# A change to a kernel

A Trainium2 kernel in Tile for eight cores. Each change is traced through the code before it is run; then its result is given, and at the end why.

## The inputs

From the reference program:

~~~python
kernel_name = 'mk_seq_preln_d1_jaxref_r2_cea20f'
~~~

The reference program's inputs, by name, type and shape, before any split over the cores:

~~~text
L0_attn_x: bfloat16 [4, 2048, 512]
L0_attn_ocr_context: bfloat16 [4, 1024, 512]
L0_attn_Wq: bfloat16 [512, 512]
L0_attn_bq: bfloat16 [512]
L0_attn_Wk: bfloat16 [512, 512]
L0_attn_bk: bfloat16 [512]
L0_attn_Wv: bfloat16 [512, 512]
L0_attn_bv: bfloat16 [512]
L0_attn_Wo: bfloat16 [512, 512]
L0_attn_bo: bfloat16 [512]
L0_attn_ocr_bias: bfloat16 [512]
L0_ffn_weight: bfloat16 [512, 512]
L0_ffn_bias: bfloat16 [512]
~~~

## The kernel

This version passes the check below.

~~~python
import math
from collections import deque
from contextlib import ExitStack
import ml_dtypes
import numpy as np
import concourse.bass as bass
from concourse import mybir
BF = mybir.dt.bfloat16
F32 = mybir.dt.float32
I32 = mybir.dt.int32
AF = mybir.ActivationFunctionType
ALU = mybir.AluOpType
AX = mybir.AxisListType
PSUM = bass.MemoryType.PSUM
D = 512
SCALE = 1.0 / math.sqrt(32.0)
BAND = 0.1
EPS = 1e-5
SAFE = (60.0 / SCALE) ** 2
def input_shard_spec():
    return {}
def _band_table():
    m = np.ones((128, 132), np.float32)
    for k in range(128):
        m[k, k:k + 5] = math.exp(BAND)
    return m.astype(ml_dtypes.bfloat16)
def _select_table():
    m = np.zeros((128, 32), np.float32)
    for f in range(128):
        m[f, 8 * (f // 32):8 * (f // 32) + 8] = 1.0
    return m.astype(ml_dtypes.bfloat16)
def _shift_table():
    m = np.zeros((128, 132), np.float32)
    for q in range(128):
        m[q, q:q + 5] = BAND / SCALE
    return m
def _edge_table():
    t = np.ones((8, 128, 4), np.float32)
    e = math.exp(BAND)
    for r in range(8):
        if r % 2 == 0:
            t[r, 0, 0] = t[r, 0, 1] = t[r, 1, 1] = e
        else:
            t[r, 126, 2] = t[r, 127, 2] = t[r, 127, 3] = e
    return t.reshape(1024, 4).astype(ml_dtypes.bfloat16)
def kernel(tc, ins, outs):
    nc = tc.nc
    out = outs[0][:].flatten_outer_dims()
    xf = ins["L0_attn_x"][:].flatten_outer_dims()
    pid = nc.partition_id()
    other = (pid // 2) * 2048 + (1 - pid % 2) * 1024
    ident_d = nc.inline_tensor(np.eye(128, dtype=ml_dtypes.bfloat16), name="ident_c")
    band_d = nc.inline_tensor(_band_table(), name="band_c")
    edge_d = nc.inline_tensor(_edge_table(), name="edge_c")
    sel_d = nc.inline_tensor(_select_table(), name="sel_c")
    shift_d = nc.inline_tensor(_shift_table(), name="shift_c")
    ENG = mybir.EngineType
    outer = ExitStack()
    cp = outer.enter_context(tc.tile_pool(name="const", bufs=1))
    big = outer.enter_context(tc.tile_pool(name="big", bufs=1))
    with ExitStack() as st:
        wk = st.enter_context(tc.tile_pool(name="work", bufs=2))
        ep = st.enter_context(tc.tile_pool(name="exp", bufs=5))
        gp = st.enter_context(tc.tile_pool(name="gather", bufs=2))
        sps = st.enter_context(tc.tile_pool(name="sps", bufs=3, space=PSUM))
        ops = st.enter_context(tc.tile_pool(name="ops", bufs=1, space=PSUM))
        mps = st.enter_context(tc.tile_pool(name="mps", bufs=1, space=PSUM))
        xt = {}
        def load_x(t, eng):
            x_t = big.tile([128, 2, D], BF, name=f"x{t}")
            off = pid * 1024 + t * 128 if t < 8 else other + (t - 8) * 128
            eng.dma_start(out=x_t[:], in_=xf[bass.ds(off, 256), :].rearrange("(j p) f -> p j f", p=128))
            xt[t], xt[t + 1] = x_t[:, 0, :], x_t[:, 1, :]
        wrow = {}
        def load_w(nm, a, eng):
            w = wk.tile([128, D], BF, name="wraw", bufs=4)
            src = ins["L0_ffn_weight" if nm == "f" else f"L0_attn_W{nm}"]
            eng.dma_start(out=w[:], in_=src[a * 128:(a + 1) * 128, :])
            wrow[nm, a] = w
        def col(nm, key):
            b = cp.tile([128, 4], BF, name=nm)
            nc.scalar.dma_start(out=b[:], in_=ins[key][:].rearrange("(g p) -> p g", p=128))
            return b
        def rowb(nm, key):
            b = cp.tile([128, D], BF, name=nm)
            nc.sync.dma_start(out=b[:], in_=ins[key][:].partition_broadcast(128))
            return b
        WT = {nm: big.tile([128, 4, D], BF, name=f"WT{nm}") for nm in "kqvof"}
        hT = big.tile([128, 4, 2048], BF, name="hT")
        KT = big.tile([128, 4, 2048], BF, name="KT")
        QT = big.tile([128, 4, 1024], BF, name="QT")
        V = big.tile([128, 16, D], BF, name="V")
        OT = big.tile([128, 4, 1024], BF, name="OT")
        acc = [big.tile([128, 2, 256], F32, name=f"acc{c}") for c in range(4)]
        ident = cp.tile([128, 128], BF, name="ident")
        band = cp.tile([128, 132], BF, name="band")
        edge = cp.tile([128, 4], BF, name="edge")
        load_x(0, nc.sync)
        nc.scalar.dma_start(out=ident[:], in_=ident_d[:, :])
        for nm in "kqv":
            load_w(nm, 0, nc.scalar)
        bk = col("bk", "L0_attn_bk")
        bq = col("bq", "L0_attn_bq")
        ob = col("ob", "L0_attn_ocr_bias")
        load_x(2, nc.sync)
        sel = cp.tile([128, 32], BF, name="sel")
        nc.scalar.dma_start(out=sel[:], in_=sel_d[:, :])
        bv = rowb("bv", "L0_attn_bv")
        nc.sync.dma_start(out=band[:], in_=band_d[:, :])
        nc.sync.dma_start(out=edge[:], in_=edge_d[bass.ds(pid * 128, 128), :])
        for t in range(4, 16, 2):
            load_x(t, nc.sync)
        bo = rowb("bo", "L0_attn_bo")
        fb = rowb("fb", "L0_ffn_bias")
        for nm in "qkvo":
            lo = 0 if nm == "o" else 128
            for i in range(4):
                nc.sync.dma_start_transpose(out=WT[nm][:, i, lo:], in_=ins[f"L0_attn_W{nm}"][lo:, i * 128:(i + 1) * 128])
        for a in range(4):
            load_w("f", a, nc.sync)
        zero = cp.tile([128, D], BF, name="zero")
        nc.vector.memset(zero[:], 0.0)
        ones = cp.tile([128, 32], BF, name="ones")
        nc.vector.memset(ones[:], 1.0)
        mhalf = cp.tile([128, 2], F32, name="mhalf")
        nc.vector.memset(mhalf[:], -0.5)
        bqf = cp.tile([128, 4], F32, name="bqf")
        bkf = cp.tile([128, 4], F32, name="bkf")
        def misc(shape, dt, pro=False):
            if pro:
                return sps.tile(shape, dt, name="pm", tag="S")
            return mps.tile(shape, dt, name="mm", tag="m")
        def copy(dst, src, eng):
            (nc.scalar.copy if eng == "a" else nc.vector.tensor_copy)(dst, src)
        def transpose4(src, dst, eng="v", pro=False):
            ps = misc([128, 4, 128], BF, pro)
            for i in range(4):
                nc.tensor.transpose(ps[:, i, :], src[:, i * 128:(i + 1) * 128], ident[:])
            copy(dst, ps[:], eng)
        def wt_block(nm, a, eng="v", src=None, pro=False):
            transpose4(wrow[nm, a] if src is None else src, WT[nm][:, :, a * 128:(a + 1) * 128], eng, pro)
        def stats(srcs, tag):
            n = len(srcs)
            mv = wk.tile([128, n, 2], F32, name="mv" + tag, bufs=3)
            for j, src in enumerate(srcs):
                s6 = wk.tile([128, 6], F32, name="s6" + tag, bufs=3)
                nc.vector.bn_stats(s6[:], src)
                nc.vector.bn_aggr(mv[:, j, :], s6[:])
            rs = wk.tile([128, n], F32, name="rs" + tag, bufs=3)
            nc.gpsimd.tensor_scalar(rs[:], mv[:, :, 1], EPS, None, op0=ALU.add)
            nc.gpsimd.tensor_tensor(rs[:], rs[:], mhalf[:, :n], op=ALU.pow)
            return mv, rs
        hs = {}
        lnst = {}
        def lns(p):
            lnst[p] = stats([xt[2 * p], xt[2 * p + 1]], "a")
        def lns1(p):
            lns(p)
        def lnh(p):
            mv, rs = lnst.pop(p)
            h = wk.tile([128, 2, D], BF, name="h", bufs=3)
            for j in range(2):
                nc.vector.tensor_scalar(h[:, j, :], xt[2 * p + j], mv[:, j, 0:1], rs[:, j:j + 1], op0=ALU.subtract, op1=ALU.mult)
            hs[p] = h
        def lnT(p, eng="v"):
            h = hs.pop(p)
            ps = misc([128, 4, 256], BF, True)
            for j in range(2):
                for i in range(4):
                    nc.tensor.transpose(ps[:, i, j * 128:(j + 1) * 128], h[:, j, i * 128:(i + 1) * 128], ident[:])
            copy(hT[:, :, p * 256:(p + 1) * 256], ps[:], eng)
        cur = {}
        def mm4(ps, lhsT, rhs, start, stop):
            for j in range(4):
                nc.tensor.matmul(ps[32 * j:32 * j + 32], lhsT[:, 32 * j:32 * j + 32], rhs, start=start, stop=stop,
                                 skip_group_check=True)
        def mm_T(ps, nm, g, lo, n, rng=range(4)):
            for i in rng:
                mm4(ps, WT[nm][:, i, g * 128:(g + 1) * 128], hT[:, i, lo:lo + n], i == 0, i == 3)
        def evac_T(ps, nm, g, lo, n, eng="v"):
            dst, bias = (QT, bqf) if nm == "q" else (KT, bkf)
            if eng == "a":
                nc.scalar.activation(dst[:, g, lo:lo + n], ps, AF.Identity, bias=bias[:, g:g + 1])
            else:
                nc.vector.tensor_scalar(dst[:, g, lo:lo + n], ps, bias[:, g:g + 1], None, op0=ALU.add)
        def mm_V(ps, g, tiles):
            for j, t in enumerate(tiles):
                for i in range(4):
                    mm4(ps[:, j, :], hT[:, i, t * 128:(t + 1) * 128], WT["v"][:, i, g * 128:(g + 1) * 128], i == 0, i == 3)
        def evac_V(ps, g, t0, n):
            nc.vector.tensor_tensor(V[:, t0:t0 + n, g * 128:(g + 1) * 128], ps,
                                    bv[:, g * 128:(g + 1) * 128].unsqueeze(1).to_broadcast([128, n, 128]), op=ALU.add)
        def proj_T(nm, g, lo, n, part):
            if part == 0:
                cur[nm] = misc([128, 512], F32)
            mm_T(cur[nm][:], nm, g, lo, n, (0, 1) if part == 0 else (2, 3))
            if part:
                evac_T(cur[nm][:], nm, g, lo, n)
        def proj_V(g, t0, n, part):
            if part == 0:
                cur["v"] = misc([128, 4, 128], F32)
            mm_V(cur["v"][:, 2 * part:2 * part + 2], g, range(t0 + 2 * part, t0 + 2 * part + 2))
            if part:
                evac_V(cur["v"][:], g, t0, n)
        def kq(p, ea="v", eb="v"):
            ps = misc([128, 2, 256], F32)
            for j, nm in enumerate("kq"):
                mm_T(ps[:, j, :], nm, 0, p * 256, 256)
            evac_T(ps[:, 0, :], "k", 0, p * 256, 256, ea)
            evac_T(ps[:, 1, :], "q", 0, p * 256, 256, eb)
        def vp(p):
            ps = misc([128, 2, 128], F32)
            mm_V(ps, 0, [2 * p, 2 * p + 1])
            evac_V(ps[:], 0, 2 * p, 2)
        def kp_(p):
            ps = misc([128, 256], F32)
            mm_T(ps[:], "k", 0, p * 256, 256)
            evac_T(ps[:], "k", 0, p * 256, 256)
        units = []
        done = {}
        def visit(g, q0, qn, kts, mode=""):
            nk = 512 // qn
            for i in range(0, len(kts), nk):
                units.append((g, q0, qn, kts[i:i + nk], i == 0, i + nk >= len(kts), mode))
        def kpairs(a, b):
            return list(range(2 * a, 2 * b))
        visit(0, 0, 256, kpairs(0, 2), "A")
        visit(0, 256, 256, kpairs(0, 3), "A")
        visit(0, 512, 256, kpairs(0, 4), "A")
        visit(0, 768, 256, kpairs(0, 4), "A")
        visit(0, 0, 256, kpairs(2, 8), "B")
        visit(0, 256, 256, kpairs(3, 8), "B")
        visit(0, 512, 256, kpairs(4, 8), "B")
        visit(0, 768, 256, kpairs(4, 8), "B")
        ALL = list(range(16))
        for c, g in [(0, 1), (1, 1), (2, 1), (0, 2), (1, 2), (0, 3), (1, 3), (2, 2), (2, 3)]:
            visit(g, c * 256, 256, ALL)
            if g == 3:
                done[len(units) - 1] = [2 * c, 2 * c + 1]
        for t in (6, 7):
            for g in (1, 2, 3):
                visit(g, t * 128, 128, ALL)
            done[len(units) - 1] = [t]
        NU = len(units)
        Es, Ss = {}, {}
        def qk(u):
            g, q0, qn, kts = units[u][:4]
            for hp in range(2):
                S = sps.tile([128, 2, len(kts), qn], F32, name="S", tag="S")
                Ss[u, hp] = S
            for k, kt in enumerate(kts):
                for hh in range(4):
                    nc.tensor.matmul(Ss[u, hh // 2][:, hh % 2, k, :], KT[32 * hh:32 * hh + 32, g, kt * 128:(kt + 1) * 128],
                                     QT[32 * hh:32 * hh + 32, g, q0:q0 + qn], start=True, stop=True)
        def exps(u):
            E = ep.tile([128, 4, len(units[u][3]), units[u][2]], BF, name="E", tag="E")
            Es[u] = E
            for hp in range(2):
                nc.scalar.activation(E[:, hp * 2:hp * 2 + 2], Ss.pop((u, hp))[:], AF.Exp, scale=SCALE)
        def bands(u):
            g, q0, qn, kts = units[u][:4]
            E = Es[u]
            for k, kt in enumerate(kts):
                lo, hi = max(kt * 128 - 2, q0), min(kt * 128 + 130, q0 + qn)
                todo = []
                if kt < 8 and lo < hi:
                    o = lo - (kt * 128 - 2)
                    todo.append((lo - q0, hi - q0, band[:, o:o + hi - lo]))
                if kt == 8 and q0 + qn == 1024:
                    todo.append((qn - 2, qn, edge[:, 0:2]))
                if kt == 15 and q0 == 0:
                    todo.append((0, 2, edge[:, 2:4]))
                for a, b, m in todo:
                    sl = E[:, :, k, a:b]
                    nc.vector.tensor_tensor(sl, sl, m.unsqueeze(1).to_broadcast([128, 4, b - a]), op=ALU.mult)
                    debt[0] += 0.06 + (b - a) * 0.0022
        def pv(u):
            g, q0, qn, kts, first, last, mode = units[u]
            E = Es.pop(u)
            if first:
                cur["o"] = ops.tile([128, 2, 256], F32, name="O")
            O = cur["o"]
            for k, kt in enumerate(kts):
                end = last and k == len(kts) - 1
                for hh in range(4):
                    nc.tensor.matmul(O[32 * hh:32 * hh + 32, 0, 0:qn], V[:, kt, g * 128 + hh * 32:g * 128 + hh * 32 + 32],
                                     E[:, hh, k, :], start=(first and k == 0), stop=end, skip_group_check=True)
                for hh in range(4):
                    nc.tensor.matmul(O[32 * hh:32 * hh + 32, 1, 0:qn], ones[:], E[:, hh, k, :],
                                     start=False, stop=end, skip_group_check=True)
        debt = [0.0]
        dq = deque()
        def fin(u, tail=False):
            g, q0, qn, kts, first, last, mode = units[u]
            if not last:
                return
            O = cur["o"]
            debt[0] += 0.65
            if mode == "A":
                nc.vector.tensor_copy(acc[q0 // 256][:], O[:])
                return
            if mode == "B":
                od = acc[q0 // 256]
                nc.vector.tensor_tensor(od[:], od[:], O[:], op=ALU.add)
            else:
                od = wk.tile([128, 2, 256], F32, name="od")
                nc.vector.tensor_copy(od[:, :, :qn], O[:, :, :qn])
            for q in range(0, qn, 128):
                dq.append(lambda q=q: nc.vector.reciprocal(od[:, 1, q:q + 128], od[:, 1, q:q + 128]))
            eng = nc.vector if tail else nc.gpsimd
            dq.append(lambda: eng.tensor_tensor(OT[:, g, q0:q0 + qn], od[:, 0, :qn], od[:, 1, :qn], op=ALU.mult))
        def quant(src, dst, tag, eng=None):
            peng = eng or nc.gpsimd
            s3 = src.rearrange("p (b k) -> p b k", k=32)
            am = wk.tile([128, 16], F32, name="am" + tag)
            sc = wk.tile([128, 16], F32, name="sc" + tag)
            y = wk.tile([128, 16, 32], F32, name="y" + tag)
            m = wk.tile([128, 16, 32], F32, name="m" + tag)
            inv = wk.tile([128, 16], F32, name="inv" + tag)
            nc.vector.tensor_reduce(am[:], s3, axis=AX.X, op=ALU.max, apply_absolute_value=True)
            nc.vector.tensor_scalar(sc[:], am[:], 1.0 / 7.5, 1e-30, op0=ALU.mult, op1=ALU.max)
            nc.vector.reciprocal(inv[:], sc[:])
            peng.tensor_tensor(y[:], s3, inv[:].unsqueeze(2).to_broadcast([128, 16, 32]), op=ALU.mult)
            yield
            nc.vector.tensor_scalar(m[:].bitcast(I32), y[:].bitcast(I32), 0x7F800000, None, op0=ALU.bitwise_and)
            nc.vector.tensor_scalar(m[:], m[:], 1.0, 1.5 * 2.0 ** 20, op0=ALU.max, op1=ALU.mult)
            yield
            nc.vector.tensor_tensor(y[:], y[:], m[:], op=ALU.add)
            nc.vector.tensor_tensor(y[:], y[:], m[:], op=ALU.subtract)
            peng.tensor_tensor(dst.rearrange("p (b k) -> p b k", k=32), y[:],
                               sc[:].unsqueeze(2).to_broadcast([128, 16, 32]), op=ALU.mult)
            yield
        ov = out.rearrange("(r t p) f -> p r t f", r=8, p=128)
        flags = {}
        def send(t, mine):
            w = D + 2 if t == FLAG_T else D
            every = gp.tile([128, 8, w], BF, name=f"every{w}", bufs=1 if w > D else 2)
            with tc.collective(replica_groups=[list(range(8))], shared_outs=[every[:]], sems=1) as cc:
                (recv,) = cc.sems
                inc = cc.remote_dma_broadcast_einops(every[:], mine[:], remote_sem=recv, repeat="R p f -> S p R f")
                cc.wait_inc(recv, inc, acquire=[every[:]])
            nc.sync.dma_start(out=ov[:, :, t, :], in_=every[:, :, 0:D])
            if w > D:
                flags["every"] = every
        gm = cp.tile([128, 6], F32, name="gm")
        def guard_pieces():
            out_ = []
            cur_sq = {}
            def sq(j):
                cur_sq[j] = hT[:, :, (j % 4) * 512:(j % 4 + 1) * 512]
                src = KT[:, :, j * 512:(j + 1) * 512] if j < 4 else QT[:, :, (j - 4) * 512:(j - 3) * 512]
                nc.vector.tensor_tensor(cur_sq[j], src, src, op=ALU.mult)
            def norm(j):
                ps = misc([128, 512], F32)
                for g in range(4):
                    nc.tensor.matmul(ps[32 * g:32 * g + 32], sel[:], cur_sq[j][:, g, :], start=True, stop=True,
                                     skip_group_check=True)
                nc.vector.tensor_reduce(gm[:, j:j + 1], ps[:], axis=AX.X, op=ALU.max)
                debt[0] += 0.3
            def flag():
                mx = cp.tile([128, 2], F32, name="gmx")
                nc.vector.tensor_reduce(mx[:, 0:1], gm[:, 0:4], axis=AX.X, op=ALU.max)
                nc.vector.tensor_reduce(mx[:, 1:2], gm[:, 4:6], axis=AX.X, op=ALU.max)
                nc.vector.tensor_tensor(mx[:, 0:1], mx[:, 0:1], mx[:, 1:2], op=ALU.mult)
                fl = cp.tile([128, 2], F32, name="gfl")
                nc.vector.tensor_scalar(fl[:, 0:1], mx[:, 0:1], SAFE, -1.0, op0=ALU.is_le, op1=ALU.mult)
                nc.vector.tensor_scalar(fl[:, 1:2], fl[:, 0:1], 1.0, None, op0=ALU.add)
                flags["own"] = fl
            for j in range(6):
                out_.append((1.1, lambda j=j: sq(j)))
                if j:
                    out_.append(("P", lambda j=j: norm(j - 1)))
            out_.append(("P", lambda: norm(5)))
            out_.append((0.4, flag))
            return deque(out_)
        def ffn(t, pro=False):
            s = {}
            def a0():
                s["A"] = misc([128, 512], F32, pro)
                s["xb"] = wk.tile([128, D], F32, name="xb")
                nc.gpsimd.tensor_tensor(s["xb"][:], xt[t], bo[:], op=ALU.add)
                for g in range(2):
                    mm4(s["A"], OT[:, g, t * 128:(t + 1) * 128], WT["o"][:, g, :], g == 0, False)
            def a1():
                for g in range(2, 4):
                    mm4(s["A"], OT[:, g, t * 128:(t + 1) * 128], WT["o"][:, g, :], False, g == 3)
                x1 = wk.tile([128, D], F32, name="x1")
                nc.vector.tensor_tensor(x1[:], s["A"][:], s["xb"][:], op=ALU.add)
                s["mv"], s["rs"] = stats([x1[:]], "f")
                s["x1"] = x1
            def d0():
                s["x1b"] = wk.tile([128, D], F32, name="x1b")
                nc.gpsimd.tensor_tensor(s["x1b"][:], s["x1"][:], fb[:], op=ALU.add)
                s["h2"] = wk.tile([128, D], F32, name="h2")
                nc.vector.tensor_scalar(s["h2"][:], s["x1"][:], s["mv"][:, 0, 0:1], s["rs"][:, 0:1], op0=ALU.subtract, op1=ALU.mult)
                s["xd"] = wk.tile([128, D], BF, name="xd")
                s["q"] = quant(s["h2"][:], s["xd"][:], "f", nc.vector if pro else None)
                next(s["q"])
            def tr():
                s["xdT"] = wk.tile([128, 4, 128], BF, name="xdT")
                transpose4(s["xd"], s["xdT"][:], "v", pro)
            def f0():
                s["F"] = misc([128, 512], F32, pro)
                for i in range(2):
                    mm4(s["F"], s["xdT"][:, i, :], WT["f"][:, i, :], i == 0, False)
            def f1():
                for i in range(2, 4):
                    mm4(s["F"], s["xdT"][:, i, :], WT["f"][:, i, :], False, i == 3)
                w = D + 2 if t == FLAG_T else D
                mine = gp.tile([128, w], BF, name=f"mine{w}", bufs=1 if w > D else 2)
                nc.vector.tensor_tensor(mine[:, 0:D], s["F"][:], s["x1b"][:], op=ALU.add)
                if w > D:
                    nc.vector.tensor_copy(mine[:, D:w], flags["own"][:, 1:2].to_broadcast([128, 2]))
                send(t, mine)
            nq = lambda: next(s["q"])
            return deque([("A", a0), ("B", a1), (1.45, d0), (0.75, nq), (1.3, nq), ("P", tr), ("A", f0), ("B", f1)])
        def wf_block(a):
            s = {}
            def q0():
                s["wd"] = wk.tile([128, D], BF, name="wd", bufs=4)
                s["q"] = quant(wrow["f", a][:], s["wd"][:], "f")
                next(s["q"])
            nq = lambda: next(s["q"])
            return [(1.0, q0), (0.75, nq), (1.3, nq)], ("P", lambda: wt_block("f", a, src=s["wd"]))
        first_use = {}
        for u, (g, q0, qn, kts, *_r) in enumerate(units):
            first_use.setdefault((g, "c", q0 // 512), u)
            for kt in kts:
                first_use.setdefault((g, "k", kt // 4), u)
        def proj_pieces(g):
            out_ = []
            def add(dl, fn, *args):
                out_.append((dl, "A", lambda: fn(*args, 0)))
                out_.append((dl, "B", lambda: fn(*args, 1)))
            for b in range(2):
                add(first_use[g, "c", b] - 2, proj_T, "q", g, b * 512, 512)
            for b in range(4):
                add(first_use[g, "k", b] - 2, proj_T, "k", g, b * 512, 512)
                add(first_use[g, "k", b], proj_V, g, b * 4, 4)
            return out_
        early = {
            0: [(vp, 1), (lnT, 2), (lns1, 3)], 1: [(kq, 2), (lnh, 3)], 2: [(vp, 2), (lnT, 3), (lns1, 4)], 3: [(kq, 3), (lnh, 4)],
            4: [(vp, 3), (lns1, 5)], 5: [(lnT, 4), (lnh, 5)], 6: [(kp_, 4), (lns1, 6)], 7: [(vp, 4)], 8: [(lnT, 5), (lnh, 6)],
            9: [(kp_, 5), (lns1, 7)], 10: [(vp, 5)], 11: [(lnT, 6), (lnh, 7)], 12: [(kp_, 6)], 13: [(vp, 6)], 14: [(lnT, 7)],
            15: [(kp_, 7)], 16: [(vp, 7)],
        }
        T_MAIN = 17
        FLAG_T = 5
        with tc.manual_schedule(engines={ENG.PE, ENG.Activation, ENG.DVE, ENG.Pool}):
            warm = misc([128, 512], F32)
            def heat(n):
                for _ in range(n):
                    nc.tensor.matmul(warm[:], zero[:, :128], zero[:], start=True, stop=True, skip_group_check=True)
            heat(10)
            lns(0)
            lns(1)
            wt_block("k", 0, "a", pro=True)
            wt_block("q", 0, "a", pro=True)
            nc.gpsimd.tensor_copy(bkf[:], bk[:])
            nc.gpsimd.tensor_tensor(bqf[:], bq[:], ob[:], op=ALU.add)
            heat(6)
            lnh(0)
            lnT(0)
            heat(3)
            lnh(1)
            wt_block("v", 0, "a", pro=True)
            kq(0, "a", "v")
            lnT(1)
            qk(0)
            vp(0)
            lns(2)
            kq(1, "a", "a")
            lnh(2)
            mp = sorted((p for g in (1, 2, 3) for p in proj_pieces(g)), key=lambda p: p[0])
            due = deque(p[0] for p in mp)
            main = deque(p[1:] for p in mp)
            wfq = deque()
            for a in range(4):
                d_, p_ = wf_block(a)
                wfq.extend(d_)
                main.append(p_)
            guard = guard_pieces()
            lists = [main, wfq, guard]
            lock = None
            def step(u, kinds):
                nonlocal lock
                pe = 0
                for L in list(lists):
                    if not L:
                        lists.remove(L)
                        continue
                    if L is wfq and u < 24 or L is guard and main:
                        continue
                    kind, fn = L[0]
                    if isinstance(kind, float) != (kinds == "d") or any(L is x for x in stepped):
                        continue
                    if kinds == "d":
                        if debt[0] < 1.2:
                            debt[0] += kind
                            L.popleft()
                            stepped.append(L)
                            fn()
                        continue
                    if pe or (lock is not None and lock is not L):
                        continue
                    pe = 1
                    debt[0] += (0.65 if L is main else 1.3) if kind == "B" else 0.35 if kind == "P" else 0
                    L.popleft()
                    stepped.append(L)
                    fn()
                    lock = L if kind == "A" else None
            start_at = {}
            for u in range(NU):
                stepped = []
                debt[0] = max(0.0, debt[0] - 1.81)
                exps(u)
                if u + 1 < NU:
                    qk(u + 1)
                if u > 1:
                    pv(u - 2)
                    fin(u - 2)
                    if u - 2 in done:
                        start_at[u + 1 + units[u - 2][2] // 128] = done[u - 2]
                if u > 0:
                    bands(u - 1)
                if dq:
                    dq.popleft()()
                    debt[0] += 0.87
                if u in start_at:
                    lists.extend(ffn(t) for t in start_at[u])
                for fn, p in early.get(u, ()):
                    fn(p)
                if u >= T_MAIN:
                    step(u, "d")
                    step(u, "p")
                    while len(due) > len(main):
                        due.popleft()
                    while due and due[0] <= u and len(due) <= len(main):
                        due.popleft()
                        kind, fn = main.popleft()
                        fn()
                        lock = main if kind == "A" else None
            bands(NU - 1)
            pv(NU - 2)
            fin(NU - 2)
            pv(NU - 1)
            fin(NU - 1, True)
            while dq:
                dq.popleft()()
            while lists:
                debt[0] = 0
                stepped = []
                step(999, "d")
                step(999, "p")
            for kind, fn in ffn(7, True):
                fn()
            anyf = wk.tile([128, 1], F32, name="anyf")
            nc.vector.tensor_reduce(anyf[:], flags["every"][:, :, D], axis=AX.X, op=ALU.max)
            anyb = wk.tile([128, 1], BF, name="anyb")
            nc.vector.tensor_copy(anyb[:], anyf[:])
            fps = misc([128, 512], F32, True)
            nc.tensor.matmul(fps[0:32, 0:1], ones[:], anyb[:], start=True, stop=True)
            flag_i = cp.tile([1, 1], I32, name="flag_i")
            nc.vector.tensor_copy(flag_i[:], fps[0:1, 0:1])
    unsafe = nc.values_load(flag_i[0:1, 0:1], min_val=0, max_val=128)
    with tc.If(unsafe > 0):
        _exact(tc, out, xf, cp, dict(WT=WT, KT=KT, V=V, hT=hT, ident=ident, bq=bqf, bk=bkf, bv=bv, bo=bo, fb=fb, mhalf=mhalf),
               shift_d)
    outer.close()
def _quant_block(nc, wk, src, dst):
    s3 = src.rearrange("p (b k) -> p b k", k=32)
    am = wk.tile([128, 16], F32, name="am")
    sc = wk.tile([128, 16], F32, name="sc")
    inv = wk.tile([128, 16], F32, name="inv")
    y = wk.tile([128, 16, 32], F32, name="y")
    m = wk.tile([128, 16, 32], F32, name="m")
    nc.vector.tensor_reduce(am[:], s3, axis=AX.X, op=ALU.max, apply_absolute_value=True)
    nc.vector.tensor_scalar(sc[:], am[:], 1.0 / 7.5, 1e-30, op0=ALU.mult, op1=ALU.max)
    nc.vector.reciprocal(inv[:], sc[:])
    nc.vector.tensor_tensor(y[:], s3, inv[:].unsqueeze(2).to_broadcast([128, 16, 32]), op=ALU.mult)
    nc.vector.tensor_scalar(m[:].bitcast(I32), y[:].bitcast(I32), 0x7F800000, None, op0=ALU.bitwise_and)
    nc.vector.tensor_scalar(m[:], m[:], 1.0, 1.5 * 2.0 ** 20, op0=ALU.max, op1=ALU.mult)
    nc.vector.tensor_tensor(y[:], y[:], m[:], op=ALU.add)
    nc.vector.tensor_tensor(y[:], y[:], m[:], op=ALU.subtract)
    nc.vector.tensor_tensor(dst.rearrange("p (b k) -> p b k", k=32), y[:],
                            sc[:].unsqueeze(2).to_broadcast([128, 16, 32]), op=ALU.mult)
def _exact(tc, out, xf, cp, T, shift_d):
    nc = tc.nc
    WT, KT, V, hT, ident = T["WT"], T["KT"], T["V"], T["hT"], T["ident"]
    with ExitStack() as st:
        c1 = st.enter_context(tc.tile_pool(name="xconst", bufs=1))
        wk = st.enter_context(tc.tile_pool(name="xwork", bufs=1))
        ps = st.enter_context(tc.tile_pool(name="xps", bufs=2, space=PSUM))
        shift = c1.tile([128, 132], F32, name="shift")
        nc.sync.dma_start(out=shift[:], in_=shift_d[:, :])
        S = c1.tile([128, 2056], F32, name="Sx")
        nc.vector.memset(S[:], 0.0)
        def norm(src, dst):
            s6 = wk.tile([128, 6], F32, name="s6")
            mv = wk.tile([128, 2], F32, name="mv")
            rs = wk.tile([128, 1], F32, name="rs")
            nc.vector.bn_stats(s6[:], src)
            nc.vector.bn_aggr(mv[:], s6[:])
            nc.gpsimd.tensor_scalar(rs[:], mv[:, 1:2], EPS, None, op0=ALU.add)
            nc.gpsimd.tensor_tensor(rs[:], rs[:], T["mhalf"][:, 0:1], op=ALU.pow)
            nc.vector.tensor_scalar(dst, src, mv[:, 0:1], rs[:], op0=ALU.subtract, op1=ALU.mult)
        def transpose(src, dst, n):
            p = ps.tile([128, 4, 128], BF, name="tp")
            for i in range(n):
                nc.tensor.transpose(p[:, i, :], src[:, i * 128:(i + 1) * 128], ident[:])
            nc.vector.tensor_copy(dst, p[:, 0:n, :])
        with tc.For_i(0, 8192, 2048) as b0:
            for t in range(16):
                x = wk.tile([128, D], BF, name="x", bufs=2)
                nc.sync.dma_start(out=x[:], in_=xf[bass.ds(b0 + t * 128, 128), :])
                h = wk.tile([128, D], BF, name="h")
                norm(x[:], h[:])
                transpose(h, hT[:, :, t * 128:(t + 1) * 128], 4)
            for g in range(4):
                for b in range(4):
                    p = ps.tile([128, 512], F32, name="p")
                    for i in range(4):
                        nc.tensor.matmul(p[:], WT["k"][:, i, g * 128:(g + 1) * 128], hT[:, i, b * 512:(b + 1) * 512],
                                         start=(i == 0), stop=(i == 3))
                    nc.vector.tensor_scalar(KT[:, g, b * 512:(b + 1) * 512], p[:], T["bk"][:, g:g + 1], None, op0=ALU.add)
            for t in range(16):
                p = ps.tile([128, 512], F32, name="p")
                for i in range(4):
                    nc.tensor.matmul(p[:], hT[:, i, t * 128:(t + 1) * 128], WT["v"][:, i, :], start=(i == 0), stop=(i == 3))
                nc.vector.tensor_tensor(V[:, t, :], p[:], T["bv"][:], op=ALU.add)
            with tc.For_i(0, 2048, 128) as q0:
                qt = wk.tile([128, 4, 128], BF, name="qt")
                hq = wk.tile([128, 4, 128], BF, name="hq")
                nc.vector.tensor_copy(hq[:], hT[:, :, bass.ds(q0, 128)])
                for g in range(4):
                    p = ps.tile([128, 512], F32, name="p")
                    for i in range(4):
                        nc.tensor.matmul(p[:, 0:128], WT["q"][:, i, g * 128:(g + 1) * 128], hq[:, i, :],
                                         start=(i == 0), stop=(i == 3))
                    nc.vector.tensor_scalar(qt[:, g, :], p[:, 0:128], T["bq"][:, g:g + 1], None, op0=ALU.add)
                O = wk.tile([128, D], BF, name="O")
                for hd in range(16):
                    g, r = hd // 4, 32 * (hd % 4)
                    for b in range(4):
                        p = ps.tile([128, 512], F32, name="p")
                        nc.tensor.matmul(p[:], qt[r:r + 32, g, :], KT[r:r + 32, g, b * 512:(b + 1) * 512], start=True, stop=True)
                        nc.vector.tensor_copy(S[:, 4 + b * 512:4 + (b + 1) * 512], p[:])
                    diag = S[:, bass.ds(q0 + 2, 132)]
                    nc.vector.tensor_tensor(diag, diag, shift[:], op=ALU.add)
                    mx = wk.tile([128, 1], F32, name="mx")
                    nc.vector.tensor_reduce(mx[:], S[:, 4:2052], axis=AX.X, op=ALU.max)
                    nc.vector.tensor_scalar(mx[:], mx[:], -SCALE, None, op0=ALU.mult)
                    P = wk.tile([128, 2048], BF, name="P")
                    den = wk.tile([128, 1], F32, name="den")
                    nc.scalar.activation(P[:], S[:, 4:2052], AF.Exp, bias=mx[:], scale=SCALE, accum_out=den[:])
                    nc.vector.reciprocal(den[:], den[:])
                    PT = wk.tile([128, 16, 128], BF, name="PT")
                    for b in range(4):
                        transpose(P[:, b * 512:(b + 1) * 512], PT[:, b * 4:(b + 1) * 4, :], 4)
                    p = ps.tile([128, 512], F32, name="p")
                    for t in range(16):
                        nc.tensor.matmul(p[:, 0:32], PT[:, t, :], V[:, t, hd * 32:(hd + 1) * 32], start=(t == 0), stop=(t == 15))
                    nc.vector.tensor_scalar(O[:, hd * 32:(hd + 1) * 32], p[:, 0:32], den[:], None, op0=ALU.mult)
                OTt = wk.tile([128, 4, 128], BF, name="OTt")
                transpose(O, OTt[:], 4)
                A = ps.tile([128, 512], F32, name="p")
                for g in range(4):
                    nc.tensor.matmul(A[:], OTt[:, g, :], WT["o"][:, g, :], start=(g == 0), stop=(g == 3))
                x = wk.tile([128, D], BF, name="xq")
                nc.sync.dma_start(out=x[:], in_=xf[bass.ds(b0 + q0, 128), :])
                x1 = wk.tile([128, D], F32, name="x1")
                nc.vector.tensor_tensor(x1[:], A[:], T["bo"][:], op=ALU.add)
                nc.vector.tensor_tensor(x1[:], x1[:], x[:], op=ALU.add)
                h2 = wk.tile([128, D], F32, name="h2")
                norm(x1[:], h2[:])
                xd = wk.tile([128, D], BF, name="xd")
                _quant_block(nc, wk, h2[:], xd[:])
                xdT = wk.tile([128, 4, 128], BF, name="xdT")
                transpose(xd, xdT[:], 4)
                F = ps.tile([128, 512], F32, name="p")
                for i in range(4):
                    nc.tensor.matmul(F[:], xdT[:, i, :], WT["f"][:, i, :], start=(i == 0), stop=(i == 3))
                nc.vector.tensor_tensor(x1[:], x1[:], T["fb"][:], op=ALU.add)
                y = wk.tile([128, D], BF, name="yo")
                nc.vector.tensor_tensor(y[:], F[:], x1[:], op=ALU.add)
                nc.sync.dma_start(out=out[bass.ds(b0 + q0, 128), :], in_=y[:])
~~~

## The check

Each version is built for the chip and then run in the instruction-level simulator with its race detector on. The run must end, and the outputs must be finite and agree with the reference within bounds. A version can fail by a data race, a semaphore race, a deadlock, NaN or inf, wrong values, a read of memory that it has not written, or a refusal by the build. The simulator fills memory that was never written with NaN and refuses most reads of bytes that still belong to an earlier tile. Tile gives a tile its slot at its first write; tiles of one tag take their slots in the order in which the code first writes them, while other ready work may be reordered; a deadlock over slots is found when the kernel is built.

## Change 1, to the kernel above

~~~diff
--- before.py
+++ after.py
@@ -91,7 +91,8 @@
         QT = big.tile([128, 4, 1024], BF, name="QT")
         V = big.tile([128, 16, D], BF, name="V")
         OT = big.tile([128, 4, 1024], BF, name="OT")
-        acc = [big.tile([128, 2, 256], F32, name=f"acc{c}") for c in range(4)]
+        acc_all = big.tile([128, 4, 2, 256], F32, name="acc")
+        acc = [acc_all[:, c] for c in range(4)]
         ident = cp.tile([128, 128], BF, name="ident")
         band = cp.tile([128, 132], BF, name="band")
         edge = cp.tile([128, 4], BF, name="edge")
@@ -122,6 +123,8 @@
         nc.vector.memset(zero[:], 0.0)
         ones = cp.tile([128, 32], BF, name="ones")
         nc.vector.memset(ones[:], 1.0)
+        gflag = cp.tile([128, 2], F32, name="gflag")
+        nc.vector.memset(gflag[:], 0.0)
         mhalf = cp.tile([128, 2], F32, name="mhalf")
         nc.vector.memset(mhalf[:], -0.5)
         bqf = cp.tile([128, 4], F32, name="bqf")
@@ -297,11 +300,11 @@
             O = cur["o"]
             debt[0] += 0.65
             if mode == "A":
-                nc.vector.tensor_copy(acc[q0 // 256][:], O[:])
+                nc.vector.tensor_copy(acc[q0 // 256], O[:])
                 return
             if mode == "B":
                 od = acc[q0 // 256]
-                nc.vector.tensor_tensor(od[:], od[:], O[:], op=ALU.add)
+                nc.vector.tensor_tensor(od, od, O[:], op=ALU.add)
             else:
                 od = wk.tile([128, 2, 256], F32, name="od")
                 nc.vector.tensor_copy(od[:, :, :qn], O[:, :, :qn])
@@ -323,7 +326,7 @@
             peng.tensor_tensor(y[:], s3, inv[:].unsqueeze(2).to_broadcast([128, 16, 32]), op=ALU.mult)
             yield
             nc.vector.tensor_scalar(m[:].bitcast(I32), y[:].bitcast(I32), 0x7F800000, None, op0=ALU.bitwise_and)
-            nc.vector.tensor_scalar(m[:], m[:], 1.0, 1.5 * 2.0 ** 20, op0=ALU.max, op1=ALU.mult)
+            peng.tensor_scalar(m[:], m[:], 1.0, 1.5 * 2.0 ** 20, op0=ALU.max, op1=ALU.mult)
             yield
             nc.vector.tensor_tensor(y[:], y[:], m[:], op=ALU.add)
             nc.vector.tensor_tensor(y[:], y[:], m[:], op=ALU.subtract)
@@ -342,52 +345,58 @@
             nc.sync.dma_start(out=ov[:, :, t, :], in_=every[:, :, 0:D])
             if w > D:
                 flags["every"] = every
-        gm = cp.tile([128, 6], F32, name="gm")
-        def guard_pieces():
-            out_ = []
-            cur_sq = {}
-            def sq(j):
-                cur_sq[j] = hT[:, :, (j % 4) * 512:(j % 4 + 1) * 512]
-                src = KT[:, :, j * 512:(j + 1) * 512] if j < 4 else QT[:, :, (j - 4) * 512:(j - 3) * 512]
-                nc.vector.tensor_tensor(cur_sq[j], src, src, op=ALU.mult)
-            def norm(j):
-                ps = misc([128, 512], F32)
-                for g in range(4):
-                    nc.tensor.matmul(ps[32 * g:32 * g + 32], sel[:], cur_sq[j][:, g, :], start=True, stop=True,
-                                     skip_group_check=True)
-                nc.vector.tensor_reduce(gm[:, j:j + 1], ps[:], axis=AX.X, op=ALU.max)
-                debt[0] += 0.3
-            def flag():
-                mx = cp.tile([128, 2], F32, name="gmx")
-                nc.vector.tensor_reduce(mx[:, 0:1], gm[:, 0:4], axis=AX.X, op=ALU.max)
-                nc.vector.tensor_reduce(mx[:, 1:2], gm[:, 4:6], axis=AX.X, op=ALU.max)
-                nc.vector.tensor_tensor(mx[:, 0:1], mx[:, 0:1], mx[:, 1:2], op=ALU.mult)
-                fl = cp.tile([128, 2], F32, name="gfl")
-                nc.vector.tensor_scalar(fl[:, 0:1], mx[:, 0:1], SAFE, -1.0, op0=ALU.is_le, op1=ALU.mult)
-                nc.vector.tensor_scalar(fl[:, 1:2], fl[:, 0:1], 1.0, None, op0=ALU.add)
-                flags["own"] = fl
-            for j in range(6):
-                out_.append((1.1, lambda j=j: sq(j)))
-                if j:
-                    out_.append(("P", lambda j=j: norm(j - 1)))
-            out_.append(("P", lambda: norm(5)))
-            out_.append((0.4, flag))
-            return deque(out_)
+        gmk = cp.tile([128, 4], F32, name="gmk")
+        gmq = cp.tile([128, 4], F32, name="gmq")
+        sq = acc_all[:].rearrange("p a b c -> p (a b c)").bitcast(BF)
+        def guard_pieces(g):
+            def sqk():
+                nc.gpsimd.tensor_tensor(sq[:, 0:2048], KT[:, g, :], KT[:, g, :], op=ALU.mult)
+            def sqq():
+                nc.gpsimd.tensor_tensor(sq[:, 2048:3072], QT[:, g, :], QT[:, g, :], op=ALU.mult)
+            def norms(lo, n, dst):
+                ps = misc([128, 512], F32, True)
+                for j in range(n):
+                    nc.tensor.matmul(ps[32 * j:32 * j + 32], sel[:], sq[:, lo + j * 512:lo + (j + 1) * 512], start=True,
+                                     stop=True, skip_group_check=True)
+                nc.vector.tensor_reduce(dst[0:32 * n, g:g + 1], ps[0:32 * n], axis=AX.X, op=ALU.max)
+            return deque([(0.0, sqk), (0.0, sqq), ("wait", None), ("wait", None), ("X", lambda: norms(0, 4, gmk)), ("wait", None),
+                          ("X", lambda: norms(2048, 2, gmq))])
+        def guard_flag():
+            nrm = []
+            for i, (gsrc, n) in enumerate(((gmk, 128), (gmq, 64))):
+                gb = wk.tile([128, 4], BF, name="gb")
+                nc.vector.tensor_copy(gb[:n], gsrc[:n])
+                gt = misc([4, 128], BF, True)
+                nc.tensor.transpose(gt[:, :n], gb[:n], ident[:n, :n])
+                mx = cp.tile([4, 32], F32, name=f"gmx{i}")
+                nc.vector.tensor_reduce(mx[:], gt[:, :n].rearrange("p (b m) -> p m b", m=32), axis=AX.X, op=ALU.max)
+                nrm.append(mx)
+            ok = cp.tile([4, 32], F32, name="gok")
+            nc.vector.tensor_tensor(ok[:], nrm[0][:], nrm[1][:], op=ALU.mult)
+            nc.vector.tensor_scalar(ok[:], ok[:], SAFE, None, op0=ALU.is_le)
+            low = cp.tile([4, 1], F32, name="glow")
+            nc.vector.tensor_reduce(low[:], ok[:], axis=AX.X, op=ALU.min)
+            nc.vector.tensor_scalar(gflag[0:4, :], low[:].to_broadcast([4, 2]), -1.0, 1.0, op0=ALU.mult, op1=ALU.add)
         def ffn(t, pro=False):
             s = {}
-            def a0():
-                s["A"] = misc([128, 512], F32, pro)
+            def xb():
                 s["xb"] = wk.tile([128, D], F32, name="xb")
                 nc.gpsimd.tensor_tensor(s["xb"][:], xt[t], bo[:], op=ALU.add)
-                for g in range(2):
-                    mm4(s["A"], OT[:, g, t * 128:(t + 1) * 128], WT["o"][:, g, :], g == 0, False)
+            def wo(lo, hi):
+                if lo == 0:
+                    s["A"] = misc([128, 512], F32, pro)
+                for g in range(lo, hi):
+                    mm4(s["A"], OT[:, g, t * 128:(t + 1) * 128], WT["o"][:, g, :], g == 0, g == 3)
+            def x1():
+                s["x1"] = wk.tile([128, D], F32, name="x1")
+                nc.vector.tensor_tensor(s["x1"][:], s["A"][:], s["xb"][:], op=ALU.add)
+                s["mv"], s["rs"] = stats([s["x1"][:]], "f")
+            def a0():
+                xb()
+                wo(0, 2)
             def a1():
-                for g in range(2, 4):
-                    mm4(s["A"], OT[:, g, t * 128:(t + 1) * 128], WT["o"][:, g, :], False, g == 3)
-                x1 = wk.tile([128, D], F32, name="x1")
-                nc.vector.tensor_tensor(x1[:], s["A"][:], s["xb"][:], op=ALU.add)
-                s["mv"], s["rs"] = stats([x1[:]], "f")
-                s["x1"] = x1
+                wo(2, 4)
+                x1()
             def d0():
                 s["x1b"] = wk.tile([128, D], F32, name="x1b")
                 nc.gpsimd.tensor_tensor(s["x1b"][:], s["x1"][:], fb[:], op=ALU.add)
@@ -410,10 +419,35 @@
                 mine = gp.tile([128, w], BF, name=f"mine{w}", bufs=1 if w > D else 2)
                 nc.vector.tensor_tensor(mine[:, 0:D], s["F"][:], s["x1b"][:], op=ALU.add)
                 if w > D:
-                    nc.vector.tensor_copy(mine[:, D:w], flags["own"][:, 1:2].to_broadcast([128, 2]))
+                    nc.vector.tensor_copy(mine[:, D:w], gflag[:])
                 send(t, mine)
+            def f_tail():
+                F = [misc([128, 256], F32, True) for _ in range(2)]
+                mine = gp.tile([128, 2, 256], BF, name="mine2", tag="mine512", bufs=2)
+                for j in range(2):
+                    for i in range(4):
+                        mm4(F[j], s["xdT"][:, i, :], WT["f"][:, i, j * 256:(j + 1) * 256], i == 0, i == 3)
+                    nc.vector.tensor_tensor(mine[:, j, :], F[j][:], s["x1b"][:, j * 256:(j + 1) * 256], op=ALU.add)
+                every = gp.tile([128, 2, 8, 256], BF, name="every2", tag="every512", bufs=2)
+                with tc.collective(replica_groups=[list(range(8))], shared_outs=[every[:]], sems=2) as cc:
+                    incs = [cc.remote_dma_broadcast_einops(every[:, j], mine[:, j, :], remote_sem=cc.sems[j],
+                                                           repeat="R p f -> S p R f") for j in range(2)]
+                    for j in range(2):
+                        cc.wait_inc(cc.sems[j], incs[j], acquire=[every[:, j]])
+                for j in range(2):
+                    nc.sync.dma_start(out=ov[:, :, t, j * 256:(j + 1) * 256], in_=every[:, j])
             nq = lambda: next(s["q"])
-            return deque([("A", a0), ("B", a1), (1.45, d0), (0.75, nq), (1.3, nq), ("P", tr), ("A", f0), ("B", f1)])
+            if pro:
+                def rest():
+                    wo(3, 4)
+                    x1()
+                    d0()
+                    nq()
+                    nq()
+                    tr()
+                    f_tail()
+                return xb, lambda: wo(0, 3), rest
+            return deque([("A", a0), ("B", a1), (1.45, d0), (0.4, nq), (1.3, nq), ("P", tr), ("A", f0), ("B", f1)])
         def wf_block(a):
             s = {}
             def q0():
@@ -433,7 +467,7 @@
                 out_.append((dl, "A", lambda: fn(*args, 0)))
                 out_.append((dl, "B", lambda: fn(*args, 1)))
             for b in range(2):
-                add(first_use[g, "c", b] - 2, proj_T, "q", g, b * 512, 512)
+                add(min(first_use[g, "c", b] - 2, first_use[g, "k", 3] + 1), proj_T, "q", g, b * 512, 512)
             for b in range(4):
                 add(first_use[g, "k", b] - 2, proj_T, "k", g, b * 512, 512)
                 add(first_use[g, "k", b], proj_V, g, b * 4, 4)
@@ -445,12 +479,14 @@
             15: [(kp_, 7)], 16: [(vp, 7)],
         }
         T_MAIN = 17
-        FLAG_T = 5
+        FLAG_T = 4
         with tc.manual_schedule(engines={ENG.PE, ENG.Activation, ENG.DVE, ENG.Pool}):
             warm = misc([128, 512], F32)
             def heat(n):
                 for _ in range(n):
                     nc.tensor.matmul(warm[:], zero[:, :128], zero[:], start=True, stop=True, skip_group_check=True)
+            pre = wk.tile([128, 1], F32, name="pre")
+            nc.scalar.activation(pre[:], mhalf[:, 0:1], AF.Exp)
             heat(10)
             lns(0)
             lns(1)
@@ -467,20 +503,23 @@
             kq(0, "a", "v")
             lnT(1)
             qk(0)
+            exps(0)
+            kq(1, "a", "a")
             vp(0)
             lns(2)
-            kq(1, "a", "a")
             lnh(2)
-            mp = sorted((p for g in (1, 2, 3) for p in proj_pieces(g)), key=lambda p: p[0])
+            mp = sorted((p + (g,) for g in (1, 2, 3) for p in proj_pieces(g)), key=lambda p: p[0])
+            last_of = [-1] + [max(i for i, p in enumerate(mp) if p[3] == g) for g in (1, 2, 3)]
             due = deque(p[0] for p in mp)
-            main = deque(p[1:] for p in mp)
+            main = deque(p[1:3] for p in mp)
             wfq = deque()
             for a in range(4):
                 d_, p_ = wf_block(a)
                 wfq.extend(d_)
                 main.append(p_)
-            guard = guard_pieces()
-            lists = [main, wfq, guard]
+            guards = [guard_pieces(g) for g in range(4)]
+            lists = [main, wfq]
+            tail_xb, tail_wo, tail_rest = ffn(7, True)
             lock = None
             def step(u, kinds):
                 nonlocal lock
@@ -489,7 +528,7 @@
                     if not L:
                         lists.remove(L)
                         continue
-                    if L is wfq and u < 24 or L is guard and main:
+                    if L is wfq and u < 24:
                         continue
                     kind, fn = L[0]
                     if isinstance(kind, float) != (kinds == "d") or any(L is x for x in stepped):
@@ -513,7 +552,8 @@
             for u in range(NU):
                 stepped = []
                 debt[0] = max(0.0, debt[0] - 1.81)
-                exps(u)
+                if u:
+                    exps(u)
                 if u + 1 < NU:
                     qk(u + 1)
                 if u > 1:
@@ -530,6 +570,17 @@
                     lists.extend(ffn(t) for t in start_at[u])
                 for fn, p in early.get(u, ()):
                     fn(p)
+                if u >= 32 and guards and len(mp) + 4 - len(main) > last_of[-len(guards)]:
+                    kind, fn = guards[0].popleft()
+                    if fn:
+                        fn()
+                        debt[0] += 0.65 if kind == "X" else 0.0
+                    if not guards[0]:
+                        guards.pop(0)
+                        if not guards:
+                            guard_flag()
+                if u == 120:
+                    tail_xb()
                 if u >= T_MAIN:
                     step(u, "d")
                     step(u, "p")
@@ -543,6 +594,7 @@
             bands(NU - 1)
             pv(NU - 2)
             fin(NU - 2)
+            tail_wo()
             pv(NU - 1)
             fin(NU - 1, True)
             while dq:
@@ -552,8 +604,7 @@
                 stepped = []
                 step(999, "d")
                 step(999, "p")
-            for kind, fn in ffn(7, True):
-                fn()
+            tail_rest()
             anyf = wk.tile([128, 1], F32, name="anyf")
             nc.vector.tensor_reduce(anyf[:], flags["every"][:, :, D], axis=AX.X, op=ALU.max)
             anyb = wk.tile([128, 1], BF, name="anyb")
~~~

### Trace

1. The hunks, in diff order.
   - `acc` becomes four slices of `acc_all` [128,4,2,256] F32 (8 KiB, as before).
   - `gflag` [128,2] is added and zeroed.
   - `fin` uses the slices as access patterns.
   - `quant` moves one max/mult to `peng`.
   - The guard is rewritten: `gmk`, `gmq`, `sq` (a bf16 view of `acc_all`), `guard_pieces(g)`, `guard_flag`. It uses tag "S".
   - `ffn` is split into `xb`, `wo`, `x1`. `f_tail` uses tags "mine512" and "every512" and two semaphores.
   - Q projection deadlines are capped and `FLAG_T` is 4.
   - `pre` is added, `exps(0)` and `kq(1)` move earlier, `last_of` and the guard stepping are new, `tail_xb` runs at u=120, and `tail_wo` and `tail_rest` end the kernel.

2. Units. The A visits give 2+3+4+4 = 13 and the B visits 6+5+4+4 = 19, so units 0..31 are g=0. Nine visits of 8 fill 32..103. Tiles 6 and 7 take 12 units each, 104..115 and 116..127, so NU is 128.

3. Does `sq` overwrite live `acc`? `sq[:, 0:2048]` is 4096 bytes, which is acc[0] and acc[1]. `sq[:, 2048:3072]` is acc[2], and acc[3] is never touched.
   - Guard 0 has `last_of[-4]` = -1 and starts at u=32 with `sqk`; `sqq` follows at u=33.
   - B visits end at units 18, 23, 27 and 31, and `fin` comes at u=20, 25, 29 and 33. Each queues three `dq` entries, popped one per trip. acc[2]'s last entry is popped at u=31.
   - So acc[0..2] are finished in program order before `sq` is written. Later visits use `od` from `wk`. Ordering between DVE and Pool follows from Tile's tracking on the same tile. Closed.

4. Are KT and QT complete when a guard squares them? `len(mp) + 4 - len(main)` is the number of popped pieces, since four `wf` pieces were appended to `main`. It must exceed the last index of group g. The capped Q deadlines are 39, 63 and 79 for g = 1, 2, 3, and the last V deadlines are 38, 62 and 78. Guard 3 therefore runs from about u=80 and ends near 87. Sorting is stable, so each "A" stays next to its "B". `sqk` of the next group is emitted after both norms of the previous one, so write-after-read is tracked.

5. Guard shapes.
   - `norms(0,4,gmk)` writes quadrants 0..3 of one tile, each with `start=True`, and reduces all 128 rows. `norms(2048,2,gmq)` writes and reads 64 rows.
   - `guard_flag` reads `gmq[:64]` only, so no unwritten row is read. The transpose takes `gb[:n]` [n,4] with `ident[:n,:n]` into [4,n] bf16, matching the input dtype.
   - Row 32j+m holds block j, so `"p (b m) -> p m b"` takes the maximum over blocks. The final scaling by -1 and adding 1 gives 0 when safe.
   - `gflag` is memset over 128 rows before rows 0..3 are replaced. Each DVE instruction has at most one PSUM tensor input, and Pool touches only SBUF: `sq`, `KT`, `QT`, `m`. The Trainium skill's PSUM page bars GpSimd from PSUM, and no new Pool operand is there.

6. Does the flag reach tile 4? `done[103]` = [4,5] is reached at u=105, so `start_at` is 108. `f1` of tile 4 therefore comes after `guard_flag`. `flags["own"]` has no remaining reader, and `flags["every"]` is set by t=4.

7. Slots of tag "S". There are three slots of two banks, plus one bank each for `ops` and `mps`: eight banks.
   - In a trip, `exps(u)` frees its pair, `qk(u+1)` takes two, and `norms`, then both `gt`, share what remains. Each is read by a DVE reduce emitted before the next allocation. Could a wait on `S(u+1)` close a cycle? `exps(u+1)` needs only earlier `qk` and an E slot from an earlier `pv`, so it does not.
   - At the end A(7) holds one slot. No `qk` follows, and `step` pieces use tag "m". `tail_rest` frees A in `x1`; then the transpose and two F tiles fit in three slots.

8. Prologue. `exps(0)` follows `qk(0)`, which needs only `kq(0)`. `kq(1)` needs `lnT(1)`, emitted before. `vp(0)` then takes the single "m" slot after ACT evacuates `kq(1)`, and nothing earlier waits on `vp(0)`. The loop skips `exps(0)` through `if u:`, so `Ss.pop` is not repeated. `pre` reads the memset `mhalf`, and nothing reads `pre`.

9. Slot "xb" (2 buffers). `tail_xb` at u=120 holds one until the tail. Could it starve tile 6? Tiles 4 and 5 start at 108 and their `a0`/`a1` are emitted by about 111, since PE pieces are not held by `debt`. That leaves xb(6) and xb(7), in either order, on two slots. Closed.

10. `tail_wo` reads OT for g=0..2 of tile 7. `fin(119)` is at u=121 and `fin(123)` at u=125, whose two `dq` entries go at 125 and 126. g=0 was finished at u=35. All are emitted before `tail_wo`. g=3 is written by the drained `dq` before `wo(3, 4)`. Flags are `g == 0` start and `g == 3` stop, in a tile of its own. The generator gets one `next` in `d0` and two from `nq`, for three yields.

11. `f_tail`. `mine[:, j, :]` is written for both j before the sends. Each broadcast has its own semaphore and its own wait acquiring `every[:, j]`, and the output DMAs come after. The tile sizes equal "mine512" and "every512". The peers' readiness goes through `shared_outs=[every[:]]`; its internals are not printed, so nothing is claimed of them beyond distinct semaphores.

12. SBUF space is tight, so in bytes, with tiles rounded up to 32.
    - `big` 110592; `exp` 5×4096 = 20480.
    - `gather` 16384+8224+2048+1056 = 27712.
    - `work`: large tiles 47104, am/sc/inv 384, stats 576, anyf/anyb 128, `pre` and `gb` 128: 48320.
    - `const`: old tiles without the removed guard ones 5024, new 512: 5536.
    - The sum is 212640, against about 212,800 (about 208 KiB). It fits by about 200 bytes. Rounding to 64 would put the earlier version at 213248, above the limit, yet that version builds, so the 32-byte count is the consistent one. The fit is narrow.

13. `peng.tensor_scalar` on `m`: DVE writes `m`, Pool updates it, DVE reads it, all tracked. `m` is a power of two, so the product with 1.5·2^20 is exact and values are unchanged.

14. Weighing. No ordering, shape or slot fault was found. The riskiest access is `sq` over `acc_all`, closed by acc[2]'s last `dq` entry at u=31 against `sqq` at u=33. Remaining doubt lies in the narrow margin and in the two-semaphore collective. The forecast is a pass.

Verdict before the run: it passes the check (chance of passing: 77 in 100).

### Result

The version passed the check.

## Why change 1 passed

A near version read memory that it had not written, or went out of bounds:

~~~text
concourse.bass_interp.WorkerFailure: Worker process crashed during simulation: 1 (exit code 1), 2 (exit code 1), 3 (exit code 1), 4 (exit code 1), 5 (exit code 1), 6 (exit code 1), 7 (exit code 1), 8 (exit code 1)
Worker 1 raised RuntimeError: Attempt to read data for sbuf tensor QT_132 (id: 13) accessed memory that's partially uninitialized
(The other workers' errors are in this exception's `raised`, and on stderr.)
~~~

From that version to this one:

~~~diff
--- before.py
+++ after.py
@@ -468,5 +468,5 @@
                 out_.append((dl, "B", lambda: fn(*args, 1)))
             for b in range(2):
-                add(first_use[g, "c", b] - 2, proj_T, "q", g, b * 512, 512)
+                add(min(first_use[g, "c", b] - 2, first_use[g, "k", 3] + 1), proj_T, "q", g, b * 512, 512)
             for b in range(4):
                 add(first_use[g, "k", b] - 2, proj_T, "k", g, b * 512, 512)
@@ -509,7 +509,8 @@
             lns(2)
             lnh(2)
-            mp = sorted((p for g in (1, 2, 3) for p in proj_pieces(g)), key=lambda p: p[0])
+            mp = sorted((p + (g,) for g in (1, 2, 3) for p in proj_pieces(g)), key=lambda p: p[0])
+            last_of = [-1] + [max(i for i, p in enumerate(mp) if p[3] == g) for g in (1, 2, 3)]
             due = deque(p[0] for p in mp)
-            main = deque(p[1:] for p in mp)
+            main = deque(p[1:3] for p in mp)
             wfq = deque()
             for a in range(4):
@@ -570,5 +571,5 @@
                 for fn, p in early.get(u, ()):
                     fn(p)
-                if u >= 32 and guards and len(main) <= 4 + 20 * (len(guards) - 1):
+                if u >= 32 and guards and len(mp) + 4 - len(main) > last_of[-len(guards)]:
                     kind, fn = guards[0].popleft()
                     if fn:
~~~

The place that could break most easily is `sqq`, which reads all of `QT[:, g, :]` while that group's Q projections still sit in `main`. Each group has 20 pieces.

The near version sorted g=2's second Q block by `first_use[g, "c", b] - 2`: its first use is unit 88, so the deadline was 86. That is behind 18 pieces of g=3 (deadlines 70 to 78), at indices 56 and 57. Its guard test, `len(main) <= 4 + 20 * (len(guards) - 1)`, only counted pieces. With two guards left it opened after 40 pops: 20 of g=1, 18 of g=2, 2 of g=3. One piece leaves per trip from u=17, so `sqq` came at u=58, while the block was due out at u=73 and 74. Half of `QT[:, 2, :]` was unwritten. The message names `QT_132` as partially uninitialized; besides `sqq` only `qk` reads QT, and each block is emitted before the `qk` that uses it, so the reader was `sqq`.

Now `first_use[g, "k", 3] + 1` caps that deadline at 63, so the groups are contiguous, and `last_of` is -1, 19, 39, 59. The test `> last_of[-len(guards)]` ties each guard to its own last piece. Either edit alone would order the write first (not run). The rule, that a read needs earlier written bytes, comes from the check and the message.

On a chip. No chip run of this version is shown, and a pass in the simulator leaves that open.

The trace in hindsight. Step 4 decided it: it asked whether KT and QT are complete and closed that with the popped count, `last_of` and the capped deadlines 39, 63, 79, which recount correctly.

One statement there is false: "Guard 3 therefore runs from about u=80 and ends near 87". One piece leaves `main` per trip from u=17, and the `due` loop pops one more at u=39 (the capped deadline 39), so 60 are out after u=75, and its seven entries run at u=76 to 82. The safety finding is unaffected.

Step 14 named `sq` over `acc_all` as riskiest, yet the near failure lay in step 4's QT read. Step 9's "by about 111" is an estimate. Step 11 left the peers' readiness open because it is not printed. The pass settles the narrow margin and, in the simulator, the two-semaphore collective.

To carry over. When a reader is released by a count of pieces taken from a deadline-sorted queue, work out the sorted order and check that the count covers every piece that writes what it reads; a late deadline can put one group's piece behind another group's.
